# A change to a kernel

A Trainium2 kernel in raw Bass. Each change is traced through the code before it is run; then its result is given, and at the end why.

## The inputs

From the reference program:

~~~python
kernel_name = 'mk_seq_postln_d1_jaxref_r4_17ef04'
~~~

The reference program's inputs, by name, type and shape:

~~~text
L0_attn_x: float32 [32, 512, 256]
L0_attn_Wk: float32 [256, 256]
L0_attn_Wv: float32 [256, 256]
L0_attn_Wr: float32 [256, 256]
L0_attn_Wo: float32 [256, 256]
L0_attn_spatial_decay: float32 [256]
L0_attn_spatial_first: float32 [256]
L0_attn_mix_k: float32 [256]
L0_attn_mix_v: float32 [256]
L0_attn_mix_r: float32 [256]
L0_ffn_attention_mask: float32 [4, 1, 1024, 1024]
L0_ffn_position_ids: int32 [4, 1024]
L0_ffn_router_w: float32 [256, 1]
L0_ffn_router_b: float32 [1]
L0_ffn_wq: float32 [256, 256]
L0_ffn_wk: float32 [256, 256]
L0_ffn_wv: float32 [256, 256]
L0_ffn_wo: float32 [256, 256]
L0_ffn_w1: float32 [256, 1024]
L0_ffn_w2: float32 [1024, 256]
L0_ffn_ln1: float32 [256]
L0_ffn_ln2: float32 [256]
~~~

## The kernel

This version passes the check below. Parts that the changes do not touch are left out, as marked.

~~~python
import concourse.bass as bass
from concourse import mybir
from contextlib import ExitStack
import numpy as np
def rwkv_then_selected_block_kernel(nc, x_chan, w_attn, columns, mask_rows, positions,
                                    router_w, router_b, w_qk, w_v, w_o, w_up, w_down,
                                    out):
    fp32 = mybir.dt.float32
    i32 = mybir.dt.int32
    u32 = mybir.dt.uint32
    ALU = mybir.AluOpType
    ACT = mybir.ActivationFunctionType
    AX = mybir.AxisListType
    P = 128
    B, C, T = x_chan.shape
    CC = C // P
    TJ = T // P
    HALF = C // 4
    EPS = 1e-5
# ... lines 20 to 24 left out
    NP = B // 2
    H, HD = 16, 16
    F = w_up.shape[1]
    FC = F // P
    GP = 2
    NG = NP // GP
    SEQS = ((0, 16), (16, 28), (28, 32))
    SA = 16
    S = 1024
# ... lines 34 to 41 left out
    with ctx:
        def sb(name, shape, dt=fp32):
            return ctx.enter_context(nc.sbuf_tensor(name, shape, dt))
        def sem(name):
            return ctx.enter_context(nc.semaphore(name))
# ... lines 47 to 60 left out
        mhalf = sb("mhalf", [P, 2 * TJ])
# ... lines 62 to 72 left out
        top = [0]
        def place(*shape):
# ... lines 75 to 77 left out
            a = arena[:, top[0]:top[0] + n]
            top[0] += n
            assert top[0] <= ARENA, top[0]
            if len(shape) == 2:
                a = a.rearrange("p (a b) -> p a b", b=shape[1])
            elif len(shape) == 3:
                a = a.rearrange("p (a b c) -> p a b c", b=shape[1], c=shape[2])
            return a
        def both(*shape):
            return [place(*shape), place(*shape)]
        xt = [place(TJ, C) for _ in range(RING)]
        st6 = both(TJ, 6)
        stat = both(TJ, 7)
        nm = both(TJ)
        xc = [place(CC, T) for _ in range(RING)]
        MIXED = top[0]
        xm = both(3, T)
        ek = place(CC, T)
        er = both(CC, T)
        aa = place(CC, T)
        bb = place(CC, T)
        num = both(CC, T)
        den = both(CC, T)
        ld = both(CC, T)
        gg = both(CC, T)
        LAST = 5 * T
        assert top[0] <= ARENA - LAST
        top[0] = ARENA - LAST
# ... lines 106 to 112 left out
        ps = ctx.enter_context(nc.psum_tensor("ps", [P, 8, 512], fp32))
# ... lines 114 to 120 left out
        def half_at(at, a, b):
            return halves[:, at:at + a * b].rearrange("p (a b) -> p a b", b=b)
        wup_hi, wup_lo = half_at(0, CC, F), half_at(CC * F, CC, F)
        wdn_hi, wdn_lo = half_at(2 * CC * F, FC, C), half_at(2 * CC * F + FC * C, FC, C)
# ... lines 125 to 131 stand in the diff
        wseq = [sb("wseq0", [B, T]), sb("wseq1", [B, T])]
        topv = sb("topv", [B, K])
        ties = sb("ties", [B, K])
# ... lines 135 to 148 left out
        sel = sb("sel", [P, 2, NP])
        rowf = sb("rowf", [P, 2, NP])
        row_i = sb("row_i", [P, NP], i32)
        msk_i = sb("msk_i", [P, NP], i32)
# ... lines 153 to 161 left out
        fst = sb("fst", [P, 2, GP, 10])
        dtick = sb("dtick", [P, 1])
        top[0] = 0
        h2T = place(CC, NP * P)
        x1 = place(NP, C)
        top[0] = MIXED
        hn = both(C)
        hnT = both(CC, P)
        rq = both(2 * C)
        rtmp = place(2 * C)
        qT = both(CC, P)
# ... lines 173 to 198 stand in the diff
            return wa[:, q, :, :].rearrange("p c o -> p (c o)") if q < 3 else mask_ring[q % 3]
        def xsel(q):
            return kept[:, q, :] if q < 4 else x_later[:, q - 4, :]
        def xsel_group(g):
            return kept[:, GP * g:GP * (g + 1), :] if GP * g < 4 else x_later[:, GP * g - 4:GP * (g + 1) - 4, :]
# ... lines 204 to 260 left out
        idx_ready = sem("idx_ready")
# ... lines 262 to 284 left out
        qT_done = sem("qT_done")
        kblk_done = sem("kblk_done")
# ... lines 287 to 292 left out
        pT_done = sem("pT_done")
# ... lines 294 to 299 left out
        x1_done = sem("x1_done")
        w_staged = sem("w_staged")
        w_split = sem("w_split")
        w_rounded = sem("w_rounded")
        h2_rounded = sem("h2_rounded")
        h2_split = sem("h2_split")
        u_rounded = sem("u_rounded")
        u_split = sem("u_split")
# ... lines 308 to 310 left out
        hn2_made = sem("hn2_made")
        hn2_turned = sem("hn2_turned")
        h2T_done = sem("h2T_done")
# ... lines 314 to 322 stand in the diff
        x2_pow_done = sem("x2_pow_done")
        outr_ready = sem("outr_ready")
        scattered = sem("scattered")
        rows_in = [sem(f"rows_in{k}") for k in range(8)]
        mrow_in = [sem(f"mrow_in{k}") for k in range(3)]
        chan_v = x_chan.rearrange("b (c p) t -> b p c t", p=P)
        out_v = out.rearrange("b (j p) c -> b p j c", p=P)
# ... lines 330 to 335 stand in the diff
        block = ctx.enter_context(nc.Block())
        DEPTH = 3
        LOOPED = 4
        def periods(eng, period):
            for k in range(RING):
                period(At(0, k))
            with eng.Fori(1, LOOPED) as i:
                for k in range(RING):
                    period(At(i, k))
        def last_periods(period, first=LOOPED * RING, past=B + DEPTH):
            for n in range(first, past):
                period(At(n // RING, n % RING))
# ... lines 348 to 354 left out
        def tables_of(first):
            return 2 if 2 * first + 1 < MB else 1
        def pair(n):
            return At(n // RING, n % RING)
        class At:
            def __init__(self, i, k, ring=RING):
                self.i, self.k, self.ring = i + k // ring, k % ring, ring
                self.n = self.i * ring + self.k
                self.par, self.turn = self.k % 2, self.i * (ring // 2) + self.k // 2
            def back(self, d):
                return At(self.i, self.k - d, self.ring)
            def exists(self):
                return not isinstance(self.n, int) or 0 <= self.n < B
            def below(self, count):
                return not isinstance(self.n, int) or self.n < count
            def is_pair(self, back):
                return not isinstance(self.n, int) or 0 <= self.n - back < NP
            def had(self, d):
                return not isinstance(self.n, int) or self.n >= d
        def by_twos(eng, count, step):
            for n in range(count):
                step(At(n // 2, n % 2, 2))
        @block.sync
        def _(sp):
            sp.dma_start(cols[:, :], columns).then_inc(small_in, 16)
            sp.dma_start(rwb[:, :], router_w.rearrange("(a c) -> a c", a=1).to_broadcast([P, C])).then_inc(small_in, 16)
            sp.dma_start(rbb[:, :], router_b.rearrange("(a c) -> a c", a=1).to_broadcast([P, 1])).then_inc(small_in, 16)
# ... lines 382 to 414 left out
            sp.wait_ge(w_split, 4)
            sp.dma_start(w_stage.rearrange("p (c o) -> p c o", o=C), w_down.rearrange("(c p) o -> p c o", p=P)).then_inc(w_staged, 16)
        @block.gpsimd
        def _(pool):
# ... lines 419 to 423 left out
            g.memset(mhalf[:, :], -0.5).then_inc(consts_made, 1)
# ... lines 425 to 442 left out
            def differences_of(s):
                pool.wait_ge(chan_in[s.k], 48 * (s.i + 1))
                pool.wait_ge(scaled, s.n)
                g.tensor_tensor(diff[:, :], xc[s.k][:, 0, :], xs[s.k][:, :], ALU.subtract).then_inc(diff_made, 1)
# ... lines 447 to 451 left out
            def log_sum_of(s):
                pool.wait_ge(ld_done, s.n + 1)
                pool.wait_ge(ls_done, s.n + 1)
                g.tensor_tensor(ld[s.par][:, :, :], ld[s.par][:, :, :], er[s.par][:, :, :], ALU.add).then_inc(sum_done, 1)
            def gate_of(s):
# ... lines 457 to 460 left out
                g.tensor_tensor(gg[s.par][:, :, :], num[s.par][:, :, :], ld[s.par][:, :, :], ALU.mult).then_inc(g_ready, 1)
            def scale_of(s):
# ... lines 463 to 465 left out
                g.tensor_tensor(stat[s.par][:, :, S1:S2 + 1], stat[s.par][:, :, VE:VN + 1], mhalf[:, 0:2 * TJ].rearrange("p (j a) -> p j a", a=2), ALU.pow).then_inc(s2_done, 1)
                pool.wait_ge(s2_done, s.n + 1)
                g.tensor_tensor(nm[s.par][:, :], stat[s.par][:, :, MEAN], stat[s.par][:, :, S2], ALU.mult).then_inc(nm_done, 1)
                g.tensor_copy(stats_all[:, s.n, :, :], stat[s.par][:, :, :]).then_inc(stats_kept, 1)
            pool.wait_ge(mixed, 1)
            def gather_rows(q, batch):
                pool.wait_ge(idx_ready, batch)
                past = SEQS[group_of(q)][1]
                for k in range(RING):
                    pool.wait_ge(row_out[k], 16 * len(range(k, past, RING)))
                g.indirect_dma_start(xsel(q), None, out_rows[0:past * T, :],
                                     bass.IndirectOffsetOnAxis(ap=row_i[:, q:q + 1], axis=0)).then_inc(rows_in[q % 8], 16)
            def gather_mask(q):
                if q >= 6:
                    pool.wait_ge(mt_turned, q - 2)
                g.indirect_dma_start(mrow(q), None, mask_rows,
                                     bass.IndirectOffsetOnAxis(ap=msk_i[:, q:q + 1], axis=0)).then_inc(mrow_in[q % 3], 16)
            def normed(q):
                pool.wait_ge(rows_in[q % 8], 16 * (q // 8 + 1))
                if q >= 2:
                    pool.wait_ge(hn_turned, q - 1)
                g.tensor_scalar(hn[q % 2], xsel(q), slotval[:, q, 2:3], None, ALU.mult).then_inc(hn_made, 1)
            def x_of(q):
                pool.wait_ge(hn_made, q + 1)
                g.tensor_scalar(xsel(q), xsel(q), slotval[:, q, 0:1], None, ALU.mult).then_inc(x_made, 1)
# ... lines 491 to 497 left out
            def normed2(q):
# ... lines 499 to 501 left out
                g.tensor_scalar(hn2[q % 2], x1[:, q, :], norm2[q % 2][:, 2:3], None, ALU.mult).then_inc(hn2_made, 1)
            def value_tiles_cleared():
# ... lines 504 to 508 left out
                for k in range(RING):
                    g.tensor_copy(vblk[k].rearrange("p b (n d) -> p (b n) d", d=34)[:, :, 32:34], hind[:, :].unsqueeze(1).to_broadcast([P, H, 2])).then_inc(zeros_made, 1)
            def split_weight(n):
                hi, lo = ((wup_hi, wup_lo), (wdn_hi, wdn_lo))[n // 4]
                part = slice(512 * (n % 4), 512 * (n % 4 + 1))
                pool.wait_ge(w_rounded, n // 2 + 1)
                g.tensor_tensor(lo.rearrange("p c o -> p (c o)")[:, part], w_stage[:, part], hi.rearrange("p c o -> p (c o)")[:, part].bitcast(fp32),
                                ALU.subtract).then_inc(w_split, 1)
            def period(at):
                nxt = at.back(-1)
# ... lines 519 to 522 left out
                if at.had(1) and at.back(1).exists():
                    gate_of(at.back(1))
                if nxt.exists():
                    mixes_of(nxt)
                if at.had(2) and at.back(2).exists():
                    scale_of(at.back(2))
# ... lines 529 to 534 left out
                if at.n == 29:
                    for q in range(0, 3):
                        gather_rows(q, 1)
                if at.n == 30:
                    gather_rows(3, 2)
            def attention_begun():
                pool.wait_ge(r_ready, B - 1)
                for q in range(2):
                    normed(q)
                    x_of(q)
                pool.wait_ge(k_ready, B)
                gather_mask(0)
            periods(pool, period)
            last_periods(period, past=B)
            pool.wait_ge(r_ready, B)
            gather_mask(1)
            gate_of(At(0, B - 1))
            gather_mask(2)
# ... lines 553 to 555 left out
                    g.memset(pr[par][:, :, KC:K], 0.0).then_inc(zeros_made, 1)
            for q in range(NP + 4):
                if 4 <= q:
# ... lines 559 to 567 stand in the diff
                    gather_rows(5, 2)
                if q == 3:
                    gather_rows(6, 3)
                    gather_rows(7, 3)
                if q == 5:
                    for late in range(8, 11):
                        gather_rows(late, 4)
                if q == 7:
                    for late in range(11, 14):
# ... lines 577 to 604 stand in the diff
            mm = nc.tensor.matmul
            def keep_warm(bank, count):
                for _ in range(count):
                    mm(ps[:, bank, 0:P], ident[:, :], ident[:, :], start=True, stop=True)
            def projections(s):
                pe.wait_ge(mixed, s.n + 1)
                for m, bank, ready, used in ((0, psK, k_ready, den_done), (1, psV, v_ready, num_done), (2, psR, r_ready, clamp_done)):
# ... lines 612 to 615 left out
                    for o in range(CC):
                        for c in range(CC):
                            rhs = xm[s.par][:, m, :] if c == 0 else xc[s.k][:, c, :]
                            last = mm(bank[:, o, :], wa[:, m, c, o * P:(o + 1) * P], rhs, start=(c == 0), stop=(c == CC - 1))
                    last.then_inc(ready, 1)
            def outputs(s):
# ... lines 622 to 625 left out
                for j in range(TJ):
                    tokens = slice(j * P, (j + 1) * P)
                    for c in range(CC):
                        mm(psY[:, j, c * P:(c + 1) * P], xc[s.k][:, c, tokens], ident[:, :], is_transpose=True, start=(c == 0), stop=False)
                    for c in range(CC):
                        last = mm(psY[:, j, :], gg[s.par][:, c, tokens], wa[:, 3, c, :], start=False, stop=(c == CC - 1))
                last.then_inc(y_ready, 1)
            def period(at):
                if at.exists():
                    projections(at)
                if at.had(1) and at.back(1).exists():
                    outputs(at.back(1))
                if isinstance(at.n, int):
                    selection(at.n)
            def weights_turn(group):
                s0, past = SEQS[group]
                ns = past - s0
                pe.wait_ge(w_ready, group + 1)
                for j in range(TJ):
                    if group == 2:
                        last = mm(ps[32 * j:32 * j + ns, 6, 384:512], weights[:, j, s0:past], ident[:, :], start=True, stop=True)
                    else:
                        last = nc.tensor.transpose(ps[0:ns, 4 + group, j * P:(j + 1) * P], weights[:, j, s0:past], ident[:, :])
                last.then_inc(w_turned, 1)
            def slots_turn(group, bank, col):
                ns = SEQS[group][1] - SEQS[group][0]
                pe.wait_ge(slots_ready, group + 1)
                for j in range(TJ):
                    nc.tensor.transpose(ps[:, bank, col + j * ns:col + (j + 1) * ns], wseq[0][0:ns, j * P:(j + 1) * P], ident[0:ns, 0:ns])
                for h in range(2):
                    last = mm(ps[h * K:(h + 1) * K, bank, col + TJ * ns:col + TJ * ns + ns // 2], thr_rows[0:ns, :], ident[0:ns, h:ns:2], start=True, stop=True)
                last.then_inc(slots_turned, 1)
            def picks(first, past, bank, col):
                pe.wait_ge(oh_made, past)
# ... lines 660 to 737 left out
            def o_turn(at):
                pe.wait_ge(o_done, at.n + 1)
                selection_b_read(at.n + 3)
                if at.had(1):
                    pe.wait_ge(x1_done, at.n)
# ... lines 743 to 745 left out
            def hn_turn(at):
# ... lines 747 to 749 left out
                if at.had(2):
                    pe.wait_ge(qT_done, at.n - 1)
                    pe.wait_ge(kblk_done, at.n - 1)
# ... lines 753 to 755 left out
            def scores(at):
                pe.wait_ge(qT_done, at.n + 1)
                pe.wait_ge(kblk_done, at.n + 1)
                if at.had(1):
                    pe.wait_ge(pT_done, at.n)
# ... lines 761 to 775 left out
            def values(at, v_before):
                pe.wait_ge(pT_done, at.n + 1)
# ... lines 778 to 783 left out
            def project_o(at):
                pe.wait_ge(oT_done, at.n + 1)
                selection_b(at.n + 3)
                for c in range(CC):
                    last = mm(ps[:, 6, 0:C], oT[at.par][:, c, :], wo[:, c, :], start=(c == 0), stop=(c == CC - 1))
                last.then_inc(o_projected, 1)
            def hn2_turn(at, q_before):
                pe.wait_ge(hn2_made, at.n + 1)
                pe.wait_ge(rope_done, q_before)
                for c in range(CC):
                    last = nc.tensor.transpose(ps[:, 7, c * P:(c + 1) * P], hn2[at.par][:, c * P:(c + 1) * P], ident[:, :])
# ... lines 795 to 823 left out
            def att_period(n):
                at = pair(n)
                if n + 1 < NP:
                    hn_turn(pair(n + 1))
                    mask_turn(pair(n + 1))
                if n < NP:
                    project_qk(at)
                if 2 <= n < NP + 2:
                    p_turn(pair(n - 2))
                if n < NP:
# ... lines 834 to 841 stand in the diff
                    qk_turn(at, min(n + 2, NP))
                if n + 1 < NP:
                    mask_pick(pair(n + 1))
                if 4 <= n:
                    hn2_turn(pair(n - 4), min(n + 1, NP))
                if 2 <= n < NP + 2:
# ... lines 848 to 855 stand in the diff
            pe.wait_ge(clamp_done, B)
            pe.wait_ge(den_done, B)
            hn_turn(pair(0))
# ... lines 859 to 861 left out
            hn_turn(pair(1))
            mask_pick(pair(0))
            outputs(At(0, B - 1))
# ... lines 865 to 875 stand in the diff
                        chunk = slice((2 * k + h) * P, (2 * k + h + 1) * P)
                        for c in range(CC):
                            for t, (w, x) in enumerate(((wup_hi, h2_hi), (wup_hi, h2_lo), (wup_lo, h2_hi))):
                                last = mm(ps[:, k, h * GP * P:(h + 1) * GP * P], w[:, c, chunk], x[g.par][:, c, :],
                                          start=(c == 0 and t == 0), stop=(c == CC - 1 and t == 2))
# ... lines 881 to 900 stand in the diff
            a = nc.scalar
            act.wait_ge(ang_ready, 1)
            a.activation(trt, trn, ACT.Sin).then_inc(sin_done, 1)
# ... lines 904 to 939 left out
            def variances_of(s):
                act.wait_ge(aggr_done, s.n + 1)
                a.activation(stat[s.par][:, :, VE], stat[s.par][:, :, VAR], ACT.Copy, bias=EPS)
                a.activation(stat[s.par][:, :, VN], stat[s.par][:, :, VAR], ACT.Copy, scale=1.0 + EPS / 4, bias=EPS * EPS / 4)
                a.activation(stat[s.par][:, :, MEAN], stat[s.par][:, :, MEAN], ACT.Copy, scale=-1.0).then_inc(t2_done, 1)
# ... lines 945 to 950 left out
            def rms_of(group):
                s0, s1 = SEQS[group]
                act.wait_ge(meansq_ready, group + 1)
                a.activation(meansq[:, s0:s1, :], meansq[:, s0:s1, :], ACT.Ln, bias=lnbias[:, 1:2]).then_inc(rms_ln, 1)
                act.wait_ge(rms_ln, group + 1)
# ... lines 956 to 985 left out
            def v_copy(at):
# ... lines 987 to 989 left out
                for b in range(2):
                    for h in range(2):
                        dst = vblk[at.k][h * K:(h + 1) * K, b, :].rearrange("p (n d) -> p n d", d=34)[:, :, h * HD:(h + 1) * HD]
                        src = ps[b * K:(b + 1) * K, 4, 0:C].rearrange("p (n d) -> p n d", d=2 * HD)[:, :, h * HD:(h + 1) * HD]
# ... lines 994 to 1002 left out
            def q_copy(at):
# ... lines 1004 to 1006 left out
                a.activation(qT[at.par].rearrange("p c k -> p (c k)"), ps[:, 5, 0:CC * P], ACT.Copy).then_inc(qT_done, 1)
            def k_copy(at):
# ... lines 1009 to 1011 left out
                last.then_inc(kblk_done, 1)
            def pT_copy(at):
# ... lines 1014 to 1016 left out
                a.activation(pT[at.par].rearrange("p n k -> p (n k)"), ps[:, 0:2, :].rearrange("p b k -> p (b k)"), ACT.Copy).then_inc(pT_done, 1)
            def oT_copy(at):
                act.wait_ge(o_turned, at.n + 1)
                a.activation(oT[at.par].rearrange("p c k -> p (c k)"), ps[:, 6, 0:C], ACT.Copy).then_inc(oT_done, 1)
            def norm2_of(at):
                act.wait_ge(x1_done, at.n + 1)
                a.activation(squares, x1[:, at.n, :], ACT.Square, accum_out=norm2[at.par][:, 0:1]).then_inc(ssq2_done, 1)
                act.wait_ge(ssq2_done, at.n + 1)
                a.activation(norm2[at.par][:, 1:2], norm2[at.par][:, 0:1], ACT.Ln, scale=1.0 / C, bias=lnbias[:, 1:2]).then_inc(ln2_done, 1)
                act.wait_ge(ln2_done, at.n + 1)
                a.activation(norm2[at.par][:, 2:3], norm2[at.par][:, 1:2], ACT.Exp, scale=-0.5).then_inc(rstd2_done, 1)
            def weight_rounded(n):
                hi = (wup_hi, wdn_hi)[n // 2]
                part = slice(1024 * (n % 2), 1024 * (n % 2 + 1))
# ... lines 1031 to 1033 left out
                a.activation(hi.rearrange("p c o -> p (c o)")[:, part], w_stage[:, part], ACT.Copy).then_inc(w_rounded, 1)
            def mask_keep(at):
                act.wait_ge(mask_picked, at.n + 1)
                for b in range(2):
                    block = slice(b * K, (b + 1) * K)
                    last = a.activation(mall[block, at.n, :], ps[block, mask_bank(at.n), 384 + b * K:384 + (b + 1) * K], ACT.Copy)
                last.then_inc(mall_done, 1)
            def h2T_copy(at):
                act.wait_ge(hn2_turned, at.n + 1)
# ... lines 1043 to 1048 stand in the diff
                    hnT_copy(pair(n + 1))
                if n == 2:
                    rows_of(At(0, B - 1))
                if n == 4:
# ... lines 1053 to 1058 stand in the diff
                    v_copy(at)
                if n == 1:
                    variances_of(At(0, B - 1))
                    rows_of(At(0, B - 3))
                    rows_of(At(0, B - 2))
                if 3 <= n < NP + 3:
                    oT_copy(pair(n - 3))
                if n < NP:
                    q_copy(at)
                    k_copy(at)
                if 4 <= n:
                    act.wait_ge(hn2_turned, n - 3)
                if n + 1 < NP:
                    mask_keep(pair(n + 1))
                if 4 <= n:
                    h2T_copy(pair(n - 4))
                if 1 <= n < NP + 1:
                    exp_p(pair(n - 1))
                if n in (10, 11, 15, 16):
                    weight_rounded({10: 0, 11: 1, 15: 2, 16: 3}[n])
            periods(act, period)
            last_periods(period, past=B)
            act.wait_ge(bm_made, 1)
            act.wait_ge(zeros_made, 2 * RING)
# ... lines 1083 to 1107 stand in the diff
            for k in range(RING):
                v.memset(xs[k][0:HALF, 0:1], 0.0).then_inc(edges_zero, 1)
# ... lines 1110 to 1121 left out
            link(v.tensor_tensor(ang.rearrange("p (n d) -> p n d", d=HF), trt[:, 0, 0:MB * TJ].unsqueeze(2).to_broadcast([P, MB * TJ, HF]),
                                 inv[:, :].unsqueeze(1).to_broadcast([P, MB * TJ, HF]), ALU.mult))
            v.tensor_scalar(trn[:, 0, :], ang, TWO_PI_INV, 0.25, ALU.mult, ALU.add)
            link(v.tensor_scalar(trn[:, 1, :], ang, TWO_PI_INV, None, ALU.mult))
            link(v.tensor_scalar(trn, trn, MAGIC, MAGIC, ALU.add, ALU.subtract))
            twice = ang.unsqueeze(1).to_broadcast([P, 2, NT])
            link(v.scalar_tensor_tensor(trt, trn, -C1, twice, ALU.mult, ALU.add))
            link(v.scalar_tensor_tensor(trt, trn, -C2, trt, ALU.mult, ALU.add))
            link(v.scalar_tensor_tensor(trt, trn, -C3, trt, ALU.mult, ALU.add))
            link(v.tensor_scalar(trt[:, 0, :], trt[:, 0, :], HALF_PI, None, ALU.add))
# ... lines 1132 to 1134 left out
            v.tensor_tensor(diff[:, :], xc[0][:, 0, :], xs[0][:, :], ALU.subtract).then_inc(diff_made, 1)
            dve.wait_ge(diff_made, 1)
            for m, done in enumerate((None, scaled, mixed)):
                last = v.scalar_tensor_tensor(xm[0][:, m, :], diff[:, :], mix[:, m:m + 1], xs[0][:, :], ALU.mult, ALU.add)
# ... lines 1139 to 1147 left out
            v.tensor_scalar(hind[:, 0:1], pcol[:, 1:2], -1.0, 1.0, ALU.mult, ALU.add)
            v.tensor_copy(hind[:, 1:2], pcol[:, 1:2]).then_inc(which_half, 1)
            link(v.tensor_scalar(seq[:, :], seq[:, :], pcol[:, 1:2], None, ALU.add))
            v.tensor_scalar(rowb[:, :], seq[:, :], float(T), None, ALU.mult)
            v.tensor_scalar(mskb[:, :], seq[:, :], float(MB - 1), float(S // T * S), ALU.min, ALU.mult)
            v.tensor_scalar(slot_no[:, :], slot_no[:, :], float(KC), None, ALU.min)
            for j in range(TJ):
                last = v.tensor_scalar(tcol[:, j:j + 1], pcol[:, 0:1], float(j * P), None, ALU.add)
            link(last)
            v.tensor_copy(tokval[:, :, :, 3], tcol[:, :].unsqueeze(1).to_broadcast([P, B, TJ]))
# ... lines 1158 to 1165 left out
            for c in range(CC):
                v.tensor_scalar(ewb[:, c, :], ewb[:, c, :], euw[:, 1, c:c + 1], None, ALU.mult).then_inc(ewb_made, 1)
            v.bn_stats(rwst[:, 0:6], rwb[:, :]).then_inc(rw_chain, 1)
            dve.wait_ge(rw_chain, 1)
            v.bn_aggr(rwst[:, 6:8], rwst[:, 0:6]).then_inc(rw_chain, 1)
            dve.wait_ge(rw_chain, 2)
            v.tensor_scalar(rwb[:, :], rwb[:, :], rwst[:, 6:7], None, ALU.subtract).then_inc(rw_chain, 1)
# ... lines 1173 to 1182 left out
            def products_of(s):
                dve.wait_ge(v_ready, s.n + 1)
                dve.wait_ge(ek_done, s.n + 1)
                v.tensor_tensor(psV[:, :, :], ek[:, :, :], psV[:, :, :], ALU.mult).then_inc(ekv_done, 1)
# ... lines 1187 to 1198 left out
            def num_of(s):
                dve.wait_ge(ekv_done, s.n + 1)
                for c in range(CC):
                    v.tensor_tensor_scan(aa[:, c, 1:T], ewb[:, c, 0:T - 1], psV[:, c, 0:T - 1], 0.0, ALU.mult, ALU.add).then_inc(scan_a_done, 1)
# ... lines 1203 to 1241 left out
            def token_weights(g):
                group = slice(*SEQS[g])
# ... lines 1244 to 1249 left out
                v.tensor_scalar(w, w, rbb[:, 0:1], None, ALU.add).then_inc(w_ready, 1)
                v.tensor_tensor(meansq[:, group, :], meansq[:, group, :], sc1, ALU.mult).then_inc(meansq_ready, 1)
                link(v.tensor_tensor(tokval[:, group, :, 0], tokval[:, group, :, 0], sc1, ALU.mult))
                v.tensor_copy(tokval[:, group, :, 1], w)
            def token_halves(g):
                group = slice(*SEQS[g])
# ... lines 1256 to 1259 left out
                v.tensor_tensor(lo, tokval[:, group, :, :], hi.bitcast(fp32), ALU.subtract).then_inc(toks_split, 1)
# ... lines 1261 to 1274 left out
            def top_round(g, n):
                rows, eight = rows_in_use(g), slice(8 * n, 8 * n + 8)
                before = wsrc if n == 0 else wseq[(n - 1) % 2]
                link(v.max(topv[rows, eight], before[rows, :]))
                if n < K // 8 - 1:
                    link(v.match_replace(wseq[n % 2][rows, :], topv[rows, eight], before[rows, :], NEG))
            def slots_chosen(g, part):
# ... lines 1282 to 1291 left out
                else:
                    link(v.scalar_tensor_tensor(e, wsrc[rows, :], last, e, ALU.is_gt, ALU.add))
                    link(v.tensor_tensor_scan(c, one, e, 0.0, ALU.mult, ALU.add))
                    v.tensor_tensor(e, e, c, ALU.mult).then_inc(slots_ready, 1)
            def slots_copied_of(g, bank, col):
                s0, past = SEQS[g]
# ... lines 1298 to 1301 left out
                v.tensor_copy(thr[:, s0 // 2:past // 2], ps[:, bank, col + TJ * ns:col + TJ * ns + ns // 2]).then_inc(slots_copied, 1)
                dve.wait_ge(slots_copied, g + 1)
            def one_hot(q):
                b = 2 * q - SEQS[group_of(q)][0]
                v.tensor_tensor(oh[:, q, :, :].rearrange("p j (h k) -> p j h k", h=2),
                                slot_of[:, :, b:b + 2].unsqueeze(3).to_broadcast([P, TJ, 2, K]),
                                slot_no[:, :].unsqueeze(1).unsqueeze(1).to_broadcast([P, TJ, 2, K]), ALU.is_equal).then_inc(oh_made, 1)
# ... lines 1309 to 1327 left out
            def selection(n):
# ... lines 1329 to 1357 left out
                if n == 31:
                    top_round(1, 1)
            periods(dve, period)
            last_periods(period, past=B)
# ... lines 1362 to 1368 left out
            def softmax_in(at):
# ... lines 1370 to 1373 left out
                mask = mall[:, at.n, :].unsqueeze(1).unsqueeze(1).to_broadcast([P, 4, 4, K])
                raw = ps[:, 0:4, 0:256].rearrange("p t (h k) -> p t h k", k=K)
                v.tensor_tensor(raw, raw, mask, ALU.add).then_inc(s_done, 1)
# ... lines 1377 to 1379 left out
                v.tensor_tensor(sc.rearrange("p (t h) k -> p t h k", t=4)[:, :, :, 0:KC], raw[:, :, :, 0:KC],
                                mx[at.par].rearrange("p (t h) -> p t h", t=4).unsqueeze(3).to_broadcast([P, 4, 4, KC]),
                                ALU.subtract).then_inc(sub_done, 1)
            def rope(at):
# ... lines 1384 to 1391 left out
                cos = trg[:, 0, at.n, :].unsqueeze(1)
                sin = trg[:, 1, at.n, :].unsqueeze(1)
                v.tensor_tensor(dst, src, cos.unsqueeze(1).to_broadcast([P, 2 * H, 2, HF]), ALU.mult)
                for half in range(2):
                    last = v.tensor_tensor(tmp[:, :, half, :], src[:, :, 1 - half, :], sin.to_broadcast([P, 2 * H, HF]), ALU.mult)
                last.then_inc(rope_part, 1)
            def output_of(at):
# ... lines 1399 to 1404 left out
                v.tensor_tensor(osb[at.par].rearrange("p (n h d) -> p n h d", h=2, d=HD), o[:, :, 0:32].rearrange("p n (h d) -> p n h d", h=2),
                                rd[at.par].rearrange("p (n h) -> p n h", h=2).unsqueeze(3).to_broadcast([P, H // 2, 2, HD]),
                                ALU.mult).then_inc(o_done, 1)
            def residual(at):
                dve.wait_ge(o_projected, at.n + 1)
# ... lines 1410 to 1419 stand in the diff
                if n == 4:
                    slots_copied_of(1, 6, 256)
# ... lines 1422 to 1426 left out
                if n == 6:
                    top_round(2, 1)
                if n == 7:
                    keep_values(11, 14, 6, 256, 5)
                if n == 8:
                    top_round(2, 5)
                if n == 9:
                    top_round(2, 7)
# ... lines 1435 to 1439 left out
                    one_hot(15)
                if n == 12:
# ... lines 1442 to 1451 stand in the diff
                    top_round(2, 0)
                    token_halves(2)
# ... lines 1454 to 1456 left out
                if n == 6:
                    top_round(2, 2)
                if n == 7:
                    top_round(2, 3)
                    top_round(2, 4)
                if n == 8:
                    top_round(2, 6)
                if n == 9:
                    slots_chosen(2, 0)
                if n == 12:
# ... lines 1467 to 1472 stand in the diff
                    mask_copy(pair(n + 1))
                if n < NP:
                    rope(at)
                selection_early(n)
                if 1 <= n < NP + 1:
                    softmax_in(pair(n - 1))
                if 2 <= n < NP + 2:
                    output_of(pair(n - 2))
# ... lines 1481 to 1486 stand in the diff
            one_hot(7)
            top_round(1, 2)
            top_round(1, 3)
            mask_copy(pair(1))
# ... lines 1491 to 1509 stand in the diff
            def mlp_period(g):
# ... lines 1511 to 1545 stand in the diff
    import numpy as np
    import concourse.bacc as bacc
    from concourse import mybir as mb
# ... lines 1549 to 1551 left out
    arrays = {
        "x_chan": x.transpose(0, 2, 1),
        "w_attn": np.stack([np.asarray(inputs["L0_attn_" + n]).T for n in ("Wk", "Wv", "Wr", "Wo")]),
        "columns": np.concatenate(
            [np.asarray(inputs["L0_" + n]).reshape(-1, 128).T for n in ("attn_spatial_first", "attn_spatial_decay", "ffn_ln1", "ffn_ln2")]
            + [np.asarray(inputs["L0_attn_mix_" + n])[:128, None] for n in "kvr"], axis=1),
# ... lines 1558 to 1561 left out
        "w_qk": np.concatenate([inputs["L0_ffn_wq"], inputs["L0_ffn_wk"]], axis=1),
# ... lines 1563 to 1572 left out
~~~

## The check

Each version is built for the chip and then run in the instruction-level simulator with its race detector on. The run must end, and the outputs must be finite and agree with the reference within bounds. A version can fail by a data race, a semaphore race, a deadlock, NaN or inf, wrong values, a read of memory that it has not written, or a refusal by the build. The simulator fills memory that was never written with NaN and refuses most reads of bytes that still belong to an earlier tile.

## Change 1, to the kernel above

~~~diff
--- before.py
+++ after.py
@@ -125,7 +125,7 @@
         rest = 2 * CC * F + 2 * FC * C
         h2_hi, h2_lo = ([half_at(rest + (2 * n + i) * CC * GP * P, CC, GP * P) for i in range(2)] for n in range(2))
         rest += 4 * CC * GP * P
-        u_hi, u_lo = half_at(rest, FC, GP * P), half_at(rest + FC * GP * P, FC, GP * P)
+        u_halves = [[half_at(at + i * FC * GP * P, FC, GP * P) for i in range(2)] for at in (rest, 0)]
         psK, psV, psR = ps[:, 0:2, :], ps[:, 2:4, :], ps[:, 4:6, :]
         psY = ps[:, 6:8, :].rearrange("p a (j c) -> p (a j) c", c=C)
         wsrc = sb("wsrc", [B, T])
@@ -173,26 +173,27 @@
         mall = place(NP, K)
         mrt = place(TJ, P)
         x_later = place(NP - 4, C)
-        after_kept = top[0]
         mx = both(H)
         rd = both(H)
         squares = place(C)
         osb = both(C)
+        oT = both(CC, P)
+        hn2 = both(C)
+        after_small = top[0]
         kblk = [place(CC, 2 * P) for _ in range(2)]
         sc = ewb.rearrange("p a (h k) -> p (a h) k", k=K)
         pT = both(H // 2, P)
-        oT = both(CC, P)
-        hn2 = both(C)
         pr = both(H, K)
         mask_ring = [place(T) for _ in range(3)]
         VB = RING * H * 34
         assert top[0] <= ARENA - VB, top[0]
         top[0] = ARENA - VB
         vblk = [place(2, H // 2 * 34) for _ in range(RING)]
-        top[0] = after_kept
+        top[0] = after_small
         uT = both(FC, GP * P)
         x2 = both(GP, C)
         share = both(GP, C)
+        top[0] = MIXED
         outr = place(NP, C)
         w_stage = wa.rearrange("p a b c -> p (a b c)")
         def mrow(q):
@@ -314,9 +315,9 @@
         up_ready = sem("up_ready")
         gelu_done = sem("gelu_done")
         down_ready = sem("down_ready")
-        x2_done = sem("x2_done")
         x2_read = sem("x2_read")
         x2_weighted = sem("x2_weighted")
+        share_done = sem("share_done")
         x2_bn_done = sem("x2_bn_done")
         x2_aggr_done = sem("x2_aggr_done")
         x2_var_ready = sem("x2_var_ready")
@@ -330,6 +331,8 @@
         out_rows = out.rearrange("b t c -> (b t) c")
         def pair_at(g, i):
             return slice(GP * g.n + i, GP * g.n + i + 1) if isinstance(g.n, int) else bass.ds(g.n * GP + i, 1)
+        def u_of(g):
+            return u_halves[1 if g.n == NG - 1 else 0]
         def first_part_over(eng):
             for k in range(RING):
                 eng.wait_ge(row_out[k], 16 * (B // RING))
@@ -559,9 +562,17 @@
                     normed2(q - 4)
                 if q < NP:
                     rope_end(q)
+                if q == 12:
+                    for late in range(14, NP):
+                        gather_rows(late, 6)
+                if q + 2 < NP:
+                    normed(q + 2)
+                    x_of(q + 2)
                 if q == 0:
                     scale_of(At(0, B - 2))
                     scores_padded()
+                if q + 3 < 14:
+                    gather_mask(q + 3)
                 if q == 1:
                     scale_of(At(0, B - 1))
                     gather_rows(4, 2)
@@ -577,28 +588,24 @@
                         gather_rows(late, 5)
                 if q == 12:
                     for late in range(14, NP):
-                        gather_rows(late, 6)
-                    for late in range(14, NP):
                         gather_mask(late)
-                if q + 2 < NP:
-                    normed(q + 2)
-                    x_of(q + 2)
-                if q + 3 < 14:
-                    gather_mask(q + 3)
                 if q in (11, 12, 16, 17):
                     for n in range(2):
                         split_weight({11: 0, 12: 2, 16: 4, 17: 6}[q] + n)
-            def store_group(n):
-                pool.wait_ge(outr_ready, n + 1)
-                for q in range(GP * n, GP * (n + 1)):
-                    g.indirect_dma_start(out_rows, bass.IndirectOffsetOnAxis(ap=row_i[:, q:q + 1], axis=0),
-                                         outr[:, q, :], None).then_inc(scattered, 16)
-            for group in range(NG):
-                pool.wait_ge(x2_var_ready, group + 1)
-                g.tensor_tensor(fst[:, group % 2, :, 9], fst[:, group % 2, :, 8], mhalf[:, 0:GP], ALU.pow).then_inc(x2_pow_done, 1)
-                if group >= 1:
-                    store_group(group - 1)
-            store_group(NG - 1)
+            def store(q):
+                pool.wait_ge(outr_ready, q + 1)
+                g.indirect_dma_start(out_rows, bass.IndirectOffsetOnAxis(ap=row_i[:, q:q + 1], axis=0),
+                                     outr[:, q, :], None).then_inc(scattered, 16)
+            for group in range(NG - 1):
+                pool.wait_ge(x2_var_ready, GP * (group + 1))
+                g.tensor_tensor(fst[:, group % 2, :, 9], fst[:, group % 2, :, 8], mhalf[:, 0:GP], ALU.pow).then_inc(x2_pow_done, GP)
+                for q in range(GP * group, GP * group + GP):
+                    store(q)
+            for i in range(GP):
+                q = NP - GP + i
+                pool.wait_ge(x2_var_ready, q + 1)
+                g.tensor_tensor(fst[:, (NG - 1) % 2, i, 9:10], fst[:, (NG - 1) % 2, i, 8:9], mhalf[:, 0:1], ALU.pow).then_inc(x2_pow_done, 1)
+                store(q)
             pool.wait_ge(scattered, 16 * NP)
         @block.tensor
         def _(pe):
@@ -834,8 +841,10 @@
                     project_v(at)
                 if 3 <= n < NP + 3:
                     o_turn(pair(n - 3))
-                if n > NP:
-                    keep_warm(3, 10)
+                if n >= NP:
+                    pe.wait_ge(qT_done, NP)
+                    pe.wait_ge(kblk_done, NP)
+                    keep_warm(5, 10)
                 if 1 <= n < NP + 1:
                     scores(pair(n - 1))
                 if n < NP:
@@ -848,8 +857,14 @@
                     values(pair(n - 2), min(n + 1, NP))
                 if 4 <= n:
                     pe.wait_ge(h2T_done, n - 3)
+                if n == NP + 2:
+                    up(At(0, 0, 2), 2, 4)
                 if 3 <= n < NP + 3:
                     project_o(pair(n - 3))
+                if n == NP + 1:
+                    pe.wait_ge(w_split, 4)
+                    pe.wait_ge(pT_done, NP)
+                    up(At(0, 0, 2), 0, 2)
                 if n == 2:
                     selection_b(n)
             pe.wait_ge(w2_in, 3 * 16)
@@ -865,11 +880,9 @@
             qk_turn(pair(0), 2)
             mask_turn(pair(1))
             mask_pick(pair(1))
-            for n in range(1, NP + 4):
-                att_period(n)
-            def up(g):
+            def up(g, first=0, past=FC // 2):
                 pe.wait_ge(h2_split, g.n + 1)
-                for k in range(FC // 2):
+                for k in range(first, past):
                     if g.had(1):
                         pe.wait_ge(gelu_done, FC // 2 * (g.n - 1) + k + 1)
                     for h in range(2):
@@ -881,20 +894,22 @@
                     last.then_inc(up_ready, 1)
             def down(g):
                 pe.wait_ge(u_split, g.n + 1)
+                u_hi, u_lo = u_of(g)
                 if g.had(2):
-                    pe.wait_ge(x2_read, g.n - 1)
+                    pe.wait_ge(x2_read, GP * (g.n - 1))
                 for i in range(GP):
                     for f in range(FC):
                         for t, (x, w) in enumerate(((u_hi, wdn_hi), (u_hi, wdn_lo), (u_lo, wdn_hi))):
-                            last = mm(ps[:, 4 + g.par, i * C:(i + 1) * C], x[:, f, i * P:(i + 1) * P], w[:, f, :],
+                            last = mm(ps[:, 4 + 2 * g.par + i, 0:C], x[:, f, i * P:(i + 1) * P], w[:, f, :],
                                       start=(f == 0 and t == 0), stop=(f == FC - 1 and t == 2))
-                last.then_inc(down_ready, 1)
+                    last.then_inc(down_ready, 1)
             def mlp_period(g):
                 if g.back(-1).below(NG):
                     up(g.back(-1))
                 down(g)
+            for n in range(1, NP + 4):
+                att_period(n)
             pe.wait_ge(w_split, 8)
-            up(At(0, 0, 2))
             by_twos(pe, NG, mlp_period)
         @block.scalar
         def _(act):
@@ -1043,6 +1058,12 @@
                 for c in range(CC):
                     last = a.activation(h2T[:, c, bass.ts(at.n, P)], ps[:, 7, c * P:(c + 1) * P], ACT.Copy, scale=gains[:, 1, c:c + 1])
                 last.then_inc(h2T_done, 1)
+            def gelu_of(g):
+                if g.had(2):
+                    act.wait_ge(u_split, g.n - 1)
+                for k in range(FC // 2):
+                    act.wait_ge(up_ready, FC // 2 * g.n + k + 1)
+                    a.activation(uT[g.par][:, 2 * k:2 * k + 2, :].rearrange("p f n -> p (f n)"), ps[:, k, :], ACT.Gelu_apprx_tanh).then_inc(gelu_done, 1)
             def att_period(n):
                 at = pair(n)
                 if n + 1 < NP:
@@ -1053,6 +1074,9 @@
                     first_part_over(act)
                 if 4 <= n:
                     norm2_of(pair(n - 4))
+                if n == NP + 3:
+                    a.preload_act_table(ACT.Gelu_apprx_tanh)
+                    gelu_of(At(0, 0, 2))
                 if 2 <= n < NP + 2:
                     pT_copy(pair(n - 2))
                 if n < NP:
@@ -1083,25 +1107,19 @@
             reciprocal_of(At(0, B - 1))
             hnT_copy(pair(1))
             v_copy(pair(0))
+            variances_of(At(0, B - 2))
             rows_of(At(0, B - 4))
             mask_keep(pair(0))
             evacuation_of(At(0, B - 1))
             q_copy(pair(0))
             k_copy(pair(0))
             mask_keep(pair(1))
-            variances_of(At(0, B - 2))
             for n in range(1, NP + 4):
                 if n == 4:
                     rms_of(2)
                 att_period(n)
-            a.preload_act_table(ACT.Gelu_apprx_tanh)
-            def gelu_of(g):
-                if g.had(2):
-                    act.wait_ge(u_split, g.n - 1)
-                for k in range(FC // 2):
-                    act.wait_ge(up_ready, FC // 2 * g.n + k + 1)
-                    a.activation(uT[g.par][:, 2 * k:2 * k + 2, :].rearrange("p f n -> p (f n)"), ps[:, k, :], ACT.Gelu_apprx_tanh).then_inc(gelu_done, 1)
-            by_twos(act, NG, gelu_of)
+            for g in range(1, NG):
+                gelu_of(At(g // 2, g % 2, 2))
         @block.vector
         def _(dve):
             v = nc.vector
@@ -1410,10 +1428,6 @@
                 dve.wait_ge(x_made, at.n + 1)
                 v.tensor_tensor(x1[:, at.n, :], ps[:, 6, 0:C], xsel(at.n), ALU.add).then_inc(x1_done, 1)
             def selection_early(n):
-                if n == 1:
-                    top_round(1, 4)
-                if n == 2:
-                    top_round(1, 7)
                 if n == 3:
                     keep_values(6, 8, 6, 256, 3)
                     slots_chosen(1, 1)
@@ -1442,10 +1456,12 @@
                     keep_values(14, NP, 6, 256, 6)
             def selection_late(n):
                 if n == 1:
+                    top_round(1, 4)
                     top_round(1, 5)
-                    top_round(1, 6)
                     token_halves(1)
                 if n == 2:
+                    top_round(1, 6)
+                    top_round(1, 7)
                     slots_chosen(1, 0)
                     token_weights(2)
                 if n == 4:
@@ -1467,6 +1483,14 @@
                     v.tensor_copy(sel[:, 0, :], slotval[:, :, 1])
                     link(v.tensor_tensor(sel[:, 1, :], slotval[:, :, 1], thr[:, :], ALU.is_gt))
                     v.tensor_scalar(sel[:, 1, :], sel[:, 1, :], -1.0, 2.0, ALU.mult, ALU.add)
+            def split_h2(g):
+                dve.wait_ge(h2T_done, GP * (g.n + 1))
+                if g.had(2):
+                    dve.wait_ge(up_ready, FC // 2 * (g.n - 1))
+                full = h2T[:, :, bass.ts(g.n, GP * P)]
+                v.tensor_copy(h2_hi[g.par], full).then_inc(h2_rounded, 1)
+                dve.wait_ge(h2_rounded, g.n + 1)
+                v.tensor_tensor(h2_lo[g.par], full, h2_hi[g.par].bitcast(fp32), ALU.subtract).then_inc(h2_split, 1)
             def att_period(n):
                 at = pair(n)
                 if n + 1 < NP:
@@ -1481,6 +1505,9 @@
                 if 3 <= n < NP + 3:
                     residual(pair(n - 3))
                 selection_late(n)
+                if n == NP:
+                    split_h2(At(0, 0, 2))
+                    split_h2(At(0, 1, 2))
             mask_copy(pair(0))
             rope(pair(0))
             one_hot(6)
@@ -1491,19 +1518,13 @@
             statistics_of(At(0, B - 1))
             for n in range(1, NP + 4):
                 att_period(n)
-            dve.wait_ge(x1_done, NP)
-            def split_h2(g):
-                dve.wait_ge(h2T_done, GP * (g.n + 1))
-                if g.had(2):
-                    dve.wait_ge(up_ready, FC // 2 * (g.n - 1))
-                full = h2T[:, :, bass.ts(g.n, GP * P)]
-                v.tensor_copy(h2_hi[g.par], full).then_inc(h2_rounded, 1)
-                dve.wait_ge(h2_rounded, g.n + 1)
-                v.tensor_tensor(h2_lo[g.par], full, h2_hi[g.par].bitcast(fp32), ALU.subtract).then_inc(h2_split, 1)
             def split_u(g):
                 dve.wait_ge(gelu_done, FC // 2 * (g.n + 1))
-                if g.had(1):
-                    dve.wait_ge(down_ready, g.n)
+                u_hi, u_lo = u_of(g)
+                if g.n == NG - 1:
+                    dve.wait_ge(up_ready, FC // 2 * NG)
+                elif g.had(1):
+                    dve.wait_ge(down_ready, GP * g.n)
                 v.tensor_copy(u_hi, uT[g.par]).then_inc(u_rounded, 1)
                 dve.wait_ge(u_rounded, g.n + 1)
                 v.tensor_tensor(u_lo, uT[g.par], u_hi.bitcast(fp32), ALU.subtract).then_inc(u_split, 1)
@@ -1511,35 +1532,42 @@
                 if g.back(-2).below(NG):
                     split_h2(g.back(-2))
                 if g.back(-1).below(NG):
+                    shares(g.back(-1))
                     split_u(g.back(-1))
-                finish(g)
-            def finish(g):
-                x2g, f, pair0 = x2[g.par], fst[:, g.par, :, :], bass.ts(g.n, GP)
-                v.tensor_tensor(share[g.par], xsel_group(g.n), sel[:, 1, pair0].unsqueeze(2).to_broadcast([P, GP, C]), ALU.mult)
-                dve.wait_ge(down_ready, g.n + 1)
-                v.tensor_tensor(x2g, ps[:, 4 + g.par, :].rearrange("p (i c) -> p i c", c=C), x1[:, pair0, :], ALU.add).then_inc(x2_read, 1)
-                dve.wait_ge(x2_read, g.n + 1)
-                v.tensor_tensor(x2g, x2g, sel[:, 0, pair0].unsqueeze(2).to_broadcast([P, GP, C]), ALU.mult).then_inc(x2_weighted, 1)
+                if g.n < NG - 1:
+                    finish(g, range(GP))
+                else:
+                    for i in range(GP):
+                        finish(g, range(i, i + 1))
+            def shares(g):
+                own = slice(GP * g.n, GP * g.n + GP)
+                if g.had(2):
+                    dve.wait_ge(outr_ready, GP * (g.n - 1))
+                weight, rest_of = (sel[:, i, own].unsqueeze(2).to_broadcast([P, GP, C]) for i in range(2))
+                v.tensor_tensor(share[g.par], xsel_group(g.n), rest_of, ALU.mult)
+                v.tensor_tensor(x2[g.par], x1[:, own, :], weight, ALU.mult).then_inc(x2_weighted, 1)
                 dve.wait_ge(x2_weighted, g.n + 1)
-                v.tensor_tensor(x2g, x2g, share[g.par], ALU.add).then_inc(x2_done, 1)
-                dve.wait_ge(x2_done, g.n + 1)
-                for i in range(GP):
-                    last = v.bn_stats(f[:, i, 0:6], x2g[:, i, :])
-                last.then_inc(x2_bn_done, 1)
-                dve.wait_ge(x2_bn_done, g.n + 1)
+                v.tensor_tensor(share[g.par], share[g.par], x2[g.par], ALU.add).then_inc(share_done, 1)
+                dve.wait_ge(share_done, g.n + 1)
+            def finish(g, part):
+                f, past = fst[:, g.par, :, :], GP * g.n + part.stop
+                for i in part:
+                    q = GP * g.n + i
+                    dve.wait_ge(down_ready, q + 1)
+                    v.scalar_tensor_tensor(x2[g.par][:, i, :], ps[:, 4 + 2 * g.par + i, 0:C], sel[:, 0, q:q + 1], share[g.par][:, i, :], ALU.mult, ALU.add).then_inc(x2_read, 1)
+                for i in part:
+                    dve.wait_ge(x2_read, GP * g.n + i + 1)
+                    v.bn_stats(f[:, i, 0:6], x2[g.par][:, i, :]).then_inc(x2_bn_done, 1)
+                dve.wait_ge(x2_bn_done, past)
                 v.memset(dtick[:, :], 0.0)
-                for i in range(GP):
-                    last = v.bn_aggr(f[:, i, 6:8], f[:, i, 0:6])
-                last.then_inc(x2_aggr_done, 1)
-                dve.wait_ge(x2_aggr_done, g.n + 1)
-                v.tensor_scalar(f[:, :, 8], f[:, :, 7], EPS, None, ALU.add).then_inc(x2_var_ready, 1)
-                dve.wait_ge(x2_pow_done, g.n + 1)
-                for i in range(GP):
-                    last = v.tensor_scalar(outr[:, pair_at(g, i), :].rearrange("p a c -> p (a c)"), x2g[:, i, :],
-                                           f[:, i, 6:7], f[:, i, 9:10], ALU.subtract, ALU.mult)
-                last.then_inc(outr_ready, 1)
-            split_h2(At(0, 0, 2))
-            split_h2(At(0, 1, 2))
+                for i in part:
+                    v.bn_aggr(f[:, i, 6:8], f[:, i, 0:6]).then_inc(x2_aggr_done, 1)
+                dve.wait_ge(x2_aggr_done, past)
+                v.tensor_scalar(f[:, part.start:part.stop, 8], f[:, part.start:part.stop, 7], EPS, None, ALU.add).then_inc(x2_var_ready, len(part))
+                dve.wait_ge(x2_pow_done, past)
+                for i in part:
+                    v.tensor_scalar(outr[:, GP * g.n + i, :], x2[g.par][:, i, :], f[:, i, 6:7], f[:, i, 9:10], ALU.subtract, ALU.mult).then_inc(outr_ready, 1)
+            shares(At(0, 0, 2))
             split_u(At(0, 0, 2))
             by_twos(dve, NG, mlp_period)
 def kernel(**inputs):
~~~

### Trace

1. The diff, hunk by hunk.
- `u_halves`: two u homes inside `halves`, at `rest` and at 0.
- Arena: `oT`, `hn2` move up; `uT`, `x2`, `share` start at `after_small`; `outr` starts at `MIXED`.
- Semaphores: `x2_done` goes, `share_done` comes. `u_of` is added.
- Pool loop: rows 14 and 15, `normed(q + 2)`, `x_of(q + 2)` and `gather_mask(q + 3)` move ahead of the other row gathers; stores become per pair.
- PE: `keep_warm` moves to bank 5 from n = 16; `up` of group 0 is split over n = 17 and 18; `down` uses banks 4 to 7.
- ACT: `gelu_of(0)` moves into n = 19; `variances_of(B-2)` moves earlier.
- DVE: `top_round` calls move; `split_h2` of groups 0 and 1 moves to n = 16; `shares`, `finish` and `split_u` are rewritten.

2. Sizes. `wup_hi` with 2048 elements and the `split_weight` parts give C = 256, F = 1024, FC = 8; `psY` gives T = 512, TJ = 4. One u half is FC*GP*P = 2048, so the home at 0 covers elements 0..4095, which is `wup_hi` plus `wup_lo`. Does group 7 overwrite weights still in use? `split_u` has `dve.wait_ge(up_ready, FC // 2 * NG)`, 32, and `up` increments four times per group, so every read of wup is over. For group 6 the wait is `down_ready` 12, six groups of two, so the home at `rest` is free.

3. Arena from `MIXED`: hn 512, hnT 512, rq 1024, rtmp 512, qT 512, mall 1024, in all 4096 elements. `outr` is 16*256 = 4096 and ends where `mrt` begins. Its first write follows `down_ready` 1, and PE is then past all attention reads. No live overlap there.

4. Offsets from `after_small`: kblk 0..1023, pT 1024..3071, pr 3072..5119, mask_ring 5120..6655. `uT[0]` covers kblk and pT[0]; `uT[1]` covers pT[1] and pr[0]; x2 covers pr[1]; share covers mask_ring[0] and [1]. `gelu_of(0)` waits `up_ready` 1, incremented at PE n = 17 after `values(pair(15))`; the Trainium skill's TensorE page says matmuls start and complete in program order, so the kblk and pT reads are over. `shares(0)` follows `residual(pair(15))`, which waits `o_projected` 16, itself after the last `p_turn` and `mask_turn`. These overlaps close.

5. PSUM. `up(0, 0..1)` writes banks 0 and 1 after `pT_done` 16, so the last pT evacuation is over. Banks 2 and 3 at n = 18 were last the scores; the pT chain of pair 15 stands behind their softmax. `keep_warm(5, 10)` first waits `qT_done` and `kblk_done` 16. `down(0)` takes banks 4 and 5; `down(1)` takes 6 and 7, behind `u_split` 2, which DVE increments after `residual(pair(15))`, and behind PE's `h2T_done` 16 wait at n = 19. No conflict shows in printed lines.

6. Can ACT at n = 19 block PE? `norm2_of(pair(15))` is issued before `gelu_of(0)`, and the latter needs `up_ready` 4, met at PE n = 18 before `hn2_turn(pair(15))`. PE then waits for `h2T_copy(pair(15))`, which ACT issues after gelu. No cycle.

7. DVE tail. `shares(g)` for g = 2 waits `outr_ready` 2, met by `finish(0)` a period before. `share_done` and `x2_weighted` go up once per group and are waited at g+1. `x2_read`, `x2_bn_done`, `x2_aggr_done` go up per pair; `past` is 2 per group, then 15 and 16 for the last two parts. `x2_var_ready` rises by `len(part)` and pool waits 2*(group+1), then 15, 16. `x2_pow_done` rises by 2, then by 1. `down(2)` waits `x2_read` 2, which frees banks 4 and 5. `wait_ge(x1_done, NP)` is removed, but the last x1 writes at n = 18 reach their reads in `shares(7)` behind several self waits, and sel is behind `h2_rounded`.

8. Pool reorder. `gather_mask` has no index wait of its own: `if q >= 6: pool.wait_ge(mt_turned, q - 2)`, then it reads `msk_i[:, q:q + 1]`. The only `pool.wait_ge(idx_ready, batch)` printed is in `gather_rows`. Which batch precedes each mask gather on pool's queue? `gather_rows(3, 2)` in period 30 covers pairs 3 to 5, so masks 3, 4 and 5 at q = 0, 1 and 2 are behind batch 2.

9. Trip q = 3. Before the change: `gather_rows(6, 3)` waited `idx_ready` 3, then `gather_mask(6)`. Now the order is rope_end(3), normed(5), x_of(5), `gather_mask(6)`, and only then `if q == 3: gather_rows(6, 3)`. The highest batch waited is 2. DVE makes batch 3 by `keep_values(6, 8, 6, 256, 3)` in `selection_early(3)`, after `rope(pair(3))`.

10. Does another wait order them? `mt_turned` 4 is met by `mask_turn(pair(3))` at PE n = 2, before batch 3 exists. `normed(5)` waits rows of pair 5 (batch 2) and `hn_turned` 4, also PE n = 2. `rope_end(3)` should depend on DVE's `rope(pair(3))`, which is issued before `keep_values`. So no printed wait places `gather_mask(6)` after the write of `msk_i[:, 6]`. The bodies of `keep_values` and `rope_end` are left out, but pairing of row and mask indices under one batch fits the old order.

11. Trip q = 5 repeats it: `gather_mask(8)` needs batch 4, while `gather_rows(8, 4)` now comes after it; the last batch waited is 3. At q = 8, `gather_mask(11)` is behind batch 5 from q = 7, and masks 14 and 15 remain behind batch 6. `normed(14)` at q = 12 is served by the hoisted row gather.

12. Forecast: the MLP rewrite closes on its counts. The hoisted `gather_mask(q + 3)` loses the `idx_ready` 3 and 4 waits, leaving the indirect DMA's read of `msk_i` unordered with the Vector write at q = 3 and q = 5. A stale or unwritten index is possible on some timing, but the unordered pair exists on every schedule, so a data race is the likely first report. The residual doubt is a wait in the lines left out.

Verdict before the run: it fails with a data race (chance of passing: 20 in 100).

### Result

The version failed with a data race.

~~~text
RaceCondition: Single-core race (core 0)
READ(msk_i) without proper synchronization with prior op WRITE(msk_i) which is DVE instruction #1019, but this READ is only synchronized with DVE instructions through #1009.
Prior Instruction I-7517 : DVE TensorCopy out=[dt.int32@msk_i_set+6:[[16, 128], [1, 2]]] in=[dt.float32@rowf_set+22:[[32, 128], [1, 2]]]  update:S[idx_ready]++1
Current Instruction I-1009 :  PL DMACopy out=[dt.float32@arena_set+22960:[[27520, 128], [1, 512]]] in=[dt.float32@mask_rows_set:[[512, 8192], [1, 512]], dt.int32@msk_i_set+6:[[16, 128], [1, 1]], R[Pool_last_index_1007]] queue=qPoolDynamic mode=Copy oob_is_err=True cce_op=AluOpType.bypass single_packet=False ant_dge_precooked=False  update:S[mrow_in0]+=16
~~~

## Trying a fix

Steps 9 to 11 hold: Pool's I-1009 gathers mask 6, raising `mrow_in0`, at q = 3, unordered with DVE #1019, the `msk_i` write raising `idx_ready`. A repair needs counts 3 and 4 before masks 6 and 8; explicit waits keep masks ahead of row gathers.

~~~diff
--- before.py
+++ after.py
@@ -572,4 +572,6 @@
                     scale_of(At(0, B - 2))
                     scores_padded()
+                if q in (3, 5):
+                    pool.wait_ge(idx_ready, 3 if q == 3 else 4)
                 if q + 3 < 14:
                     gather_mask(q + 3)
~~~

Masks 6 and 7 now follow count 3, masks 8 to 10 count 4; masks 11 to 13 already follow count 5 from q = 7. Each new wait is one that `gather_rows` makes in the same trip, so it should add no cycle. The risk is a second fault hidden behind the first, in the early `up`, the moved arena places or the rewritten tail, whose counts close where printed. Chance of passing: 83 in 100.

The patched version passed the check.

The run confirms that the two waits order the `msk_i` reads; the whole rewrite passed with them, though the patched version was not run on a chip. The patch cures the fault with no more order than needed. It gives up only the part of the hoist in which masks 6 and 8 went ahead of batches 3 and 4. A wait inside `gather_mask` would serve too.

## Why change 1 failed

The deciding rule is from the Trainium skill's architecture page: engines synchronize only through semaphores. Before the change, the mask gathers had no index wait of their own; the `pool.wait_ge(idx_ready, batch)` inside a `gather_rows` earlier on Pool's queue covered them. A chip could gather with a stale or unwritten index, hence real harm; not run on one.

The trace in hindsight. The forecast was right. Step 9 decided it, by recounting the batches waited for at q = 3. Step 10 checked the other waits and named its reliance on the left-out bodies of `keep_values` and `rope_end`; the message settles that doubt, since nothing carries DVE's order past #1009. Step 11's second pair, at q = 5, follows from the printed Pool order, but the message does not report it and the call that writes batch 4 stands in lines left out; the patched version waits for batch 4 before `gather_mask(8)`. The rewritten MLP, left as it was by the patch, passed the check in that version.

To carry over. When an instruction is moved earlier on its queue, check which preceding call held the semaphore wait that covered each of its operands, such as a gather's index tile, and recount the value waited for at each trip.
